# A change to a kernel

A Trainium2 kernel in Tile. Each change is traced through the code before it is run; then its result is given, and at the end why.

## The inputs

From the reference program:

~~~python
kernel_name = 'mk_hybrid_d1_jaxref_r4_6a0e86'
~~~

The reference program's inputs, by name, type and shape:

~~~text
L0_attn_a_x: float32 [4, 1024, 256]
L0_attn_a_w_qkv: float32 [768, 256]
L0_attn_a_w_gated: float32 [256, 256]
L0_attn_a_w_proj: float32 [256, 256]
L0_attn_a_gn_weight: float32 [256]
L0_attn_a_gn_bias: float32 [256]
L0_attn_b_time_maa_x: float32 [256]
L0_attn_b_time_maa_wkvrg: float32 [5, 256]
L0_attn_b_tm_w1: float32 [256, 160]
L0_attn_b_tm_w2: float32 [5, 32, 256]
L0_attn_b_time_decay: float32 [256]
L0_attn_b_td_w1: float32 [256, 64]
L0_attn_b_td_w2: float32 [64, 256]
L0_attn_b_time_faaaa: float32 [16, 16]
L0_attn_b_Wr: float32 [256, 256]
L0_attn_b_Wk: float32 [256, 256]
L0_attn_b_Wv: float32 [256, 256]
L0_attn_b_Wg: float32 [256, 256]
L0_attn_b_Wo: float32 [256, 256]
L0_attn_b_ln_w: float32 [256]
L0_attn_b_ln_b: float32 [256]
L0_ffn_Wg: float32 [8, 256]
L0_ffn_bg: float32 [8]
L0_ffn_w1: float32 [8, 512, 256]
L0_ffn_w2: float32 [8, 256, 256]
~~~

## The kernel

This version passes the check below. Parts that the changes do not touch are left out, as marked.

~~~python
from contextlib import ExitStack
import numpy as np
import concourse.bass as bass
import concourse.tile as tile
from concourse import mybir
from concourse.ap import dram_disjoint_views
from concourse._compat import with_exitstack
F32 = mybir.dt.float32
I32 = mybir.dt.int32
AF = mybir.ActivationFunctionType
ALU = mybir.AluOpType
AX = mybir.AxisListType
P = 128
B, T, C = 4, 1024, 256
KC = C // P
BLK = 512
NB = T // BLK
NT = BLK // P
H, D = 16, 16
GH = P // D
E = 8
DFF = 512
EPS = 1e-5
NEG = -3.0e38
GRP = 4
NBLK = B * NB
HB = NBLK // 2
HT = HB * NT
NSL = 2 * HT + E - 1
O_ID = 0
O_KEY = O_ID + P
O_TRI = O_KEY + E
O_ALL = O_TRI + P
O_STEP = O_ALL + P
O_CHAIN = O_STEP + HT
O_NUM = O_CHAIN + HT * E
N_KEEP = O_NUM + NSL
O_CAUSAL = 0
O_GAMMA = O_CAUSAL + P
O_PAR = O_GAMMA + KC * P
N_RET = O_PAR + 2
N_AVG = P
O_PICK = 0
O_SEL = O_PICK + 4 * P
O_SUM = O_SEL + 4 * 32
N_CORE = O_SUM + P
O_CEN = 0
O_VAR = O_CEN + P
O_REP = O_VAR + KC * 32
N_TAIL = O_REP + KC * P
A_RET = N_KEEP
A_AVG = A_RET + N_RET
A_CORE = A_AVG + N_AVG
A_TAIL = A_CORE + N_CORE
N_CONST = A_TAIL + N_TAIL
V_GNW, V_GNB, V_MAAX, V_MAA, V_DECAY, V_U, V_LNW, V_LNB = 0, 1, 2, 3, 8, 9, 10, 11
N_VEC = 12
# ... lines 58 to 82 left out
):
    nc = tc.nc
    mm = nc.tensor.matmul
    F = bass.MemoryType.PSUM
    def pool(name, side="left"):
        return tc.alloc_tile_pool(name=name, bufs=1, side=side, reuse_waits="tile")
    def banks(name):
        return tc.alloc_tile_pool(name=name, bufs=1, space=F, reuse_waits="tile")
    keep = pool("keep")
    small = tc.alloc_tile_pool(name="small", bufs=4)
    ps = banks("ps")
    def psum(shape, name, tag="mm"):
        t = ps.tile([P, 512], F32, name=name, tag=tag, bufs=3 if tag == "mm" else 1)
        n = int(np.prod(shape[1:]))
        if len(shape) == 2:
            return t[:, :n]
        return t[:, :n].rearrange("p (a b) -> p a b", b=shape[2])
    cst = keep.tile([P, N_KEEP], F32, name="cst")
    nc.sync.dma_start(out=cst, in_=consts[:, 0:N_KEEP])
    res = {}
    def load_x(b):
        for k in range(NB):
            r = keep.tile([P, NT, C], F32, name=f"res{b}_{k}", tag=f"res{b}_{k}")
            nc.sync.dma_start(
                out=r, in_=x[b, k * BLK : (k + 1) * BLK, :].rearrange("(i p) c -> p i c", p=P)
            )
            res[b * NB + k] = r
    load_x(0)
    vec = keep.tile([P, KC, N_VEC], F32, name="vec")
    nc.sync.dma_start(out=vec, in_=vecs.rearrange("p (k n) -> p k n", k=KC))
    ident = cst[:, O_ID : O_ID + P]
    key = cst[:, O_KEY : O_KEY + E].unsqueeze(1).to_broadcast([P, HT, E])
    before = cst[:, O_TRI : O_TRI + P]
    every = cst[:, O_ALL : O_ALL + P]
    steps = cst[:, O_STEP : O_STEP + HT].unsqueeze(1).to_broadcast([P, E, HT])
    chain = cst[:, O_CHAIN : O_CHAIN + HT * E]
    number = cst[:, O_NUM : O_NUM + NSL]
    mhalf = keep.tile([P, NT], F32, name="mhalf")
    nc.gpsimd.memset(mhalf, -0.5)
    def weight(src, name, where):
        n = src.shape[1]
        t = where.tile([P, KC, n], F32, name=name)
        nc.sync.dma_start(out=t, in_=src.rearrange("(k p) n -> p k n", p=P))
        return t
    def inv_sqrt(o, var, n, name, scale=1.0):
        t = small.tile([P, n], F32, name=name, tag=f"var{n}", bufs=2)
        nc.gpsimd.tensor_scalar(t, var, scale, EPS, ALU.mult, ALU.add)
        nc.gpsimd.tensor_tensor(o, t, mhalf[:, :n], ALU.pow)
    def stats_of(r, rstd, shift, who):
        mv = small.tile([P, NT, 2], F32, name=f"{who}mv", tag="mv")
        for i in range(NT):
            st = small.tile([P, 6], F32, name=f"{who}st", tag="st")
            nc.vector.bn_stats(st, r[:, i, :])
            nc.vector.bn_aggr(mv[:, i, :], st)
        inv_sqrt(rstd, mv[:, :, 1], NT, f"{who}ve")
        nc.gpsimd.tensor_scalar(shift, mv[:, :, 0], -1.0, None, ALU.mult)
        nc.gpsimd.tensor_tensor(shift, shift, rstd, ALU.mult)
    def across(xn, n, out, who):
        tp = psum([P, 2 * KC, P], f"{who}xtp").rearrange("p (i k) t -> p i k t", k=KC)
        for i in range(2):
            for k in range(KC):
                nc.tensor.transpose(tp[:, i, k, :], xn(2 * n + i)[:, k * P : (k + 1) * P], ident)
        nc.scalar.copy(out.rearrange("p k (i t) -> p i k t", i=2), tp)
    def project_part(zT, w, r, i, who):
        op = psum([P, 2, C], f"{who}op")
        for n in range(2):
            for c in range(KC):
                mm(op[:, n, :], lhsT=zT[:, c, (i + n) * P : (i + n + 1) * P], rhs=w[:, c, :],
                   start=(c == 0), stop=(c == KC - 1))
        nc.vector.tensor_add(r[:, i : i + 2, :], op, r[:, i : i + 2, :])
    def retention(pt, pa, wide, wqkv, wgate, wproj):
        CH = T // P
        N = B * CH
# ... lines 156 to 160 left out
        for n in range(3):
            t = pa.tile([P, H, 2 * D], F32, name=f"a_vz{n}")
            nc.gpsimd.memset(t, 0.0)
            slots.append(t)
        def normed(bk):
            r = res[bk]
            rstd = small.tile([P, NT], F32, name="a_rstd", tag="rstd")
            shift = small.tile([P, NT], F32, name="a_shift", tag="shift")
            stats_of(r, rstd, shift, "a_")
            xn = pa.tile([P, NT, C], F32, name="a_xn", tag="a_xn", bufs=1)
            for i in range(NT):
                nc.vector.tensor_scalar(
                    xn[:, i, :], r[:, i, :], rstd[:, i : i + 1], shift[:, i : i + 1],
                    ALU.mult, ALU.add,
                )
            xns[bk] = xn
            xT[bk] = pa.tile([P, KC, BLK], F32, name="a_xT", tag="a_xT", bufs=3)
        def turned(bk, n):
            across(lambda i: xns[bk][:, i, :], n, xT[bk][:, :, 2 * n * P : (2 * n + 2) * P], "a_")
        def gate(bk, m):
            if m == 0:
                gT[bk] = pt.tile([P, KC, BLK], F32, name="a_gT", tag="a_gT", bufs=4)
            gp = psum([P, BLK], "a_gp")
            for c in range(KC):
                mm(gp, lhsT=wgate[:, c, m * P : (m + 1) * P], rhs=xT[bk][:, c, :],
                   start=(c == 0), stop=(c == KC - 1))
            nc.scalar.activation(gT[bk][:, m, :], gp, AF.Silu)
        tabs = {}
        def table(i):
            tabs[i] = pa.tile([P, 2, 2 * C], F32, name="tab", tag="tab", bufs=3)
            n = 4 * C
            nc.sync.dma_start(
                out=tabs[i],
                in_=rope[:, (i % CH) * n : (i % CH + 1) * n].rearrange("p (s n) -> p s n", s=2),
            )
        def products(i):
# ... lines 197 to 205 left out
            t1 = qk[i] = pa.tile([P, 2 * C], F32, name="a_t1", tag="a_t1", bufs=3)
            t2 = pa.tile([P, 2 * C], F32, name="a_t2", tag="a_t2", bufs=2)
            nc.vector.tensor_mul(t1, qkp, tabs[i][:, 0, :])
            nc.vector.tensor_mul(t2[:, 0::2], qkp[:, 1::2], tabs[i][:, 1, 0::2])
            nc.vector.tensor_mul(t2[:, 1::2], qkp[:, 0::2], tabs[i][:, 1, 1::2])
            nc.gpsimd.tensor_add(t1, t1, t2)
            vz[i] = slots[i % 3]
            pairs = vz[i].rearrange("p (j e) d -> p j (e d)", e=2)
            for e in range(2):
                nc.scalar.copy(
                    pairs[:, :, 3 * e * D : (3 * e + 1) * D],
                    vp.rearrange("p (j e d) -> p j e d", e=2, d=D)[:, :, e, :],
                )
        def turn(i):
            tp = psum([P, 2 * KC, P], "a_tp")
            for j in range(2 * KC):
                nc.tensor.transpose(tp[:, j, :], qk[i][:, j * P : (j + 1) * P], ident)
            kT[i] = pa.tile([P, KC, P], F32, name="a_kT", tag="a_kT", bufs=2)
            qm[i] = pa.tile([P, KC, 2, P], F32, name="a_qm", tag="a_qm", bufs=2)
            qT[i] = pa.tile([P, KC, P], F32, name="a_qT", tag="a_qT", bufs=2)
            nc.scalar.copy(kT[i], tp[:, KC : 2 * KC, :])
            nc.scalar.activation(qm[i][:, :, 0, :], tp[:, 0:KC, :], AF.Copy, scale=even)
            nc.scalar.activation(qm[i][:, :, 1, :], tp[:, 0:KC, :], AF.Copy, scale=odd)
            nc.scalar.copy(qT[i], tp[:, 0:KC, :])
        def scores(i):
            sp = wide.tile([P, 4, 4, P], F32, name="a_sp", tag="a_sp")
            for g in range(KC):
                for j in range(4):
                    rows = slice(32 * j, 32 * j + 32)
                    mm(sp[:, j, 2 * g : 2 * g + 2, :], lhsT=kT[i][rows, g, :],
                       rhs=qm[i][rows, g, :, :], start=True, stop=True)
            pts[i] = pa.tile([P, 4, 4, P], F32, name="a_pt", tag="a_pt", bufs=1)
            nc.vector.tensor_mul(
                pts[i].rearrange("p j n t -> p (j n) t"), sp.rearrange("p j n t -> p (j n) t"),
                causal.unsqueeze(1).to_broadcast([P, 16, P]),
            )
        def results(i):
            b, ch = divmod(i, CH)
            if ch == 0:
                yT[b] = pt.tile([P, KC, T], F32, name="a_yT", tag="a_yT", bufs=2)
            old = state.get(i - 1) if ch else None
            yp = psum([P, KC, P], "a_yp", "yp")
            for g in range(KC):
                for n in range(3):
                    if n == 0 and old is None:
                        continue
                    for j in range(4):
                        part = slice(32 * j, 32 * j + 32)
                        mm(yp[part, g, :],
                           lhsT=old[:, g, part] if n == 0 else vz[i][:, GH * g + 2 * j + n - 1, :],
                           rhs=qT[i][:, g, :] if n == 0 else pts[i][:, j, 2 * g + n - 1, :],
                           start=(n == (old is None)), stop=(n == 2), skip_group_check=True)
            nc.scalar.copy(yT[b][:, :, ch * P : (ch + 1) * P], yp)
            if ch == CH - 1:
                return
            kv = psum([P, KC, P], "a_kv")
            for g in range(KC):
                v = vz[i][:, GH * g : GH * (g + 1), :].rearrange("p (j e) d -> p j (e d)", e=2)
                for e in range(2):
                    mm(kv[:, g, :].rearrange("p (j e d) -> p j e d", e=2, d=D)[:, :, e, :],
                       lhsT=qk[i][:, C + g * P : C + (g + 1) * P],
                       rhs=v[:, :, 3 * e * D : (3 * e + 1) * D], start=True, stop=True)
            new = pa.tile([P, KC, P], F32, name="a_state", tag="a_state", bufs=2)
            if old is None:
                nc.vector.tensor_mul(new, kv, gamma)
            else:
                ssum = pa.tile([P, KC, P], F32, name="a_ssum", tag="a_ssum", bufs=2)
                nc.vector.tensor_add(ssum, kv, old)
                nc.gpsimd.tensor_mul(new, ssum, gamma)
            state[i] = new
        def spread_in(b):
            st = small.tile([P, KC, NB, 6], F32, name="a_stats", tag="a_stats", bufs=2)
            mv = small.tile([P, KC, 2], F32, name="a_gmv", tag="a_gmv", bufs=2)
            for g in range(KC):
                for k in range(NB):
                    nc.vector.bn_stats(st[:, g, k, :], yT[b][:, g, k * BLK : (k + 1) * BLK])
                nc.vector.bn_aggr(mv[:, g, :], st[:, g, :, :])
            stats[b] = mv
        def mean_of(b):
            mv = stats[b]
            mp = psum([P, KC], "a_mp")
            mm(mp, lhsT=avg, rhs=mv[:, :, 0], start=True, stop=True)
            mean = small.tile([P, KC], F32, name="a_mean", tag="a_mean", bufs=2)
            nc.vector.tensor_copy(mean, mp)
            dev = small.tile([P, KC], F32, name="a_dev", tag="a_dev", bufs=2)
            nc.vector.tensor_sub(dev, mv[:, :, 0], mean)
            nc.vector.tensor_mul(dev, dev, dev)
            spread = small.tile([P, KC], F32, name="a_spread", tag="a_spread", bufs=2)
            nc.vector.tensor_add(spread, dev, mv[:, :, 1])
            norm[b] = (mean, spread)
        def scale_of(b):
            mean, spread = norm[b]
            vp = psum([P, KC], "a_varp")
            mm(vp, lhsT=avg, rhs=spread, start=True, stop=True)
            var = small.tile([P, KC], F32, name="a_var", tag="a_var", bufs=2)
            nc.vector.tensor_copy(var, vp)
            rstd = small.tile([P, KC], F32, name="a_rs", tag="a_rs", bufs=2)
            inv_sqrt(rstd, var, KC, "a_gve")
            scale = small.tile([P, KC], F32, name="a_scale", tag="a_scale", bufs=2)
            nc.vector.tensor_mul(scale, rstd, vec[:, :, V_GNW])
            shift = small.tile([P, KC], F32, name="a_shift", tag="a_shift", bufs=2)
            nc.vector.tensor_mul(shift, mean, scale)
            nc.vector.tensor_sub(shift, vec[:, :, V_GNB], shift)
            for k in range(NB):
                bk = b * NB + k
                for g in range(KC):
                    yn = pt.tile([P, BLK], F32, name="a_yn", tag="a_yn", bufs=2)
                    nc.scalar.activation(
                        yn, yT[b][:, g, k * BLK : (k + 1) * BLK], AF.Identity,
                        scale=scale[:, g : g + 1], bias=shift[:, g : g + 1],
                    )
                    nc.gpsimd.tensor_mul(gT[bk][:, g, :], yn, gT[bk][:, g, :])
        def plan(step, f, *a):
            fill[max(step, 0)].append((f, a))
# ... lines 320 to 333 left out
        def begin():
            table(0)
            table(1)
            normed(0)
            turned(0, 0)
            turned(0, 1)
            normed(1)
            products(0)
            products(1)
            turn(0)
        def rest(i):
            for f, a in fill[i]:
                f(*a)
# ... lines 347 to 361 left out
    class Half:
        def __init__(self, layer, half):
            self.layer, self.half = layer, half
            self.xg, self.yg, self.ev, self.xt, self.act, self.aT = {}, {}, {}, {}, {}, {}
            self.rows = {}
        def sm(self, shape, name, dt=F32, bufs=1):
            return ph.tile(shape, dt, name=name, tag=name, bufs=bufs)
        def block(self, n):
            if n == 0:
                self.logit = self.sm([P, HT, E], "m_logit")
                self.rstd = self.sm([P, HT], "m_rstd", bufs=2)
                self.shift = self.sm([P, HT], "m_shift", bufs=2)
            cols = slice(n * NT, (n + 1) * NT)
            stats_of(res[HB * self.half + n], self.rstd[:, cols], self.shift[:, cols], "m_")
        def normed(self, i, tag, bufs):
            xn = ph.tile([P, C], F32, name=tag, tag=tag, bufs=bufs)
            nc.scalar.activation(
                xn, res[HB * self.half + i // NT][:, i % NT, :], AF.Identity,
                scale=self.rstd[:, i : i + 1], bias=self.shift[:, i : i + 1],
            )
            return xn
        def logits(self, n):
            tT = ph.tile([P, KC, BLK], F32, name="m_tT", tag="m_tT", bufs=1)
# ... lines 385 to 395 left out
            )
        def route(self):
            if not hasattr(self, "pieces"):
                self.pieces = self.routing()
            next(self.pieces, None)
        def routing(self):
            sm, logit = self.sm, self.logit
            def wide(t):
                return t.unsqueeze(2).to_broadcast([P, HT, E])
# ... lines 405 to 438 left out
            mm(rp[:, 0, :], lhsT=before, rhs=both, start=True, stop=True)
            mm(rp[:, 1, :], lhsT=every, rhs=both, start=True, stop=True)
            yield
            cnt = sm([P, E, HT], "m_cnt")
            nc.vector.tensor_copy(cnt, rp[:, 1, :].rearrange("p (i e) -> p e i", e=E))
            run = sm([P, E, HT], "m_run")
            nc.vector.tensor_tensor_scan(
                run.rearrange("p e i -> p (e i)"), chain, cnt.rearrange("p e i -> p (e i)"), 0.0,
                ALU.mult, ALU.add,
            )
            more = sm([P, E, HT], "m_more")
# ... lines 450 to 454 left out
            first = sm([P, E], "m_first")
            nc.vector.tensor_tensor_scan(first, every[:, 0:E], tiles, 0.0, ALU.mult, ALU.add)
            nc.vector.tensor_sub(first, first, tiles)
            yield
            off = sm([P, E, HT], "m_off")
            nc.vector.tensor_sub(off, run, cnt)
            nc.vector.scalar_tensor_tensor(
                off, first.unsqueeze(2).to_broadcast([P, E, HT]), float(P), off, ALU.mult, ALU.add
            )
            slot = sm([P, HT, E], "m_slot")
# ... lines 465 to 469 left out
            for n in range(2):
# ... lines 471 to 473 left out
                nc.vector.tensor_reduce(f, s, AX.X, ALU.add)
                a = sm([P, HT], f"m_at{n}", I32, bufs=2)
                nc.vector.tensor_copy(a, f)
                self.at.append(a)
# ... lines 478 to 484 left out
            nc.vector.tensor_reduce(of, reach, AX.X, ALU.add)
            self.ofi = sm([P, NSL], "m_ofi", I32, bufs=2)
            nc.vector.tensor_copy(self.ofi, of)
        def send(self, i):
            xn = self.normed(i, "m_row", 6)
            for n in range(2):
                nc.gpsimd.indirect_dma_start(
                    out=xg_views[self.half][2 * i + n][:, :],
                    out_offset=bass.IndirectOffsetOnAxis(ap=self.at[n][:, i : i + 1], axis=0),
                    in_=xn, in_offset=None,
                )
        def fetch(self, j):
            if j % GRP == 0:
                n = min(GRP, NSL - j)
                t = px.tile([P, GRP, C], F32, name="m_xg", tag="m_xg", bufs=2)
# ... lines 500 to 505 left out
            tp = px2.tile([P, KC, P], F32, name="m_xtp", tag="m_xtp", bufs=2)
# ... lines 507 to 510 left out
            self.xt[j] = px.tile([P, KC, P], F32, name="m_xt", tag="m_xt", bufs=2)
            nc.scalar.copy(self.xt[j], tp)
        def up(self, j):
            hp = psum([P, DFF], "m_hp")
            for c in range(KC):
                mm(hp, lhsT=self.xt[j][:, c, :],
                   rhs=w1a[:, bass.ds(self.ev[j], 1), c, :].rearrange("p o n -> p (o n)"),
                   start=(c == 0), stop=(c == KC - 1))
            sg = px.tile([P, C], F32, name="m_sg", tag="m_sg", bufs=2)
            nc.scalar.activation(sg, hp[:, 0:C], AF.Silu)
            self.act[j] = px.tile([P, C], F32, name="m_a", tag="m_a", bufs=2)
            nc.vector.tensor_mul(self.act[j], hp[:, C : 2 * C], sg)
        def turn(self, j):
            tp = px2.tile([P, KC, P], F32, name="m_atp", tag="m_atp", bufs=2)
            for c in range(KC):
                nc.tensor.transpose(tp[:, c, :], self.act[j][:, c * P : (c + 1) * P], ident)
            self.aT[j] = px.tile([P, KC, P], F32, name="m_aT", tag="m_aT", bufs=2)
            nc.vector.tensor_copy(self.aT[j], tp)
        def down(self, j):
# ... lines 530 to 534 left out
            if j % GRP == 0:
                self.yg[j // GRP] = px.tile([P, GRP, C], F32, name="m_yg", tag="m_yg", bufs=2)
            t = self.yg[j // GRP]
            nc.scalar.copy(t[:, j % GRP, :], op)
            if j % GRP == GRP - 1 or j == NSL - 1:
                j0, n = j - j % GRP, j % GRP + 1
# ... lines 541 to 545 left out
        def expert(self, j):
            self.ev[j] = nc.tensor.value_load(
                self.ofi[0:1, j : j + 1], min_val=0, max_val=E - 1)
        def tiles(self, extra):
            self.fetch(0)
            self.expert(0)
            for j in range(NSL + 1):
                if j + 1 < NSL:
                    self.fetch(j + 1)
                if j > 0:
                    self.turn(j - 1)
                if j < NSL:
                    self.up(j)
# ... lines 559 to 564 left out
        def ask(self, i):
            for n in range(2):
                y = self.rows[i, n] = ph.tile([P, C], F32, name="m_row", tag="m_row", bufs=6)
                nc.gpsimd.indirect_dma_start(
                    out=y[:, :], out_offset=None, in_=yg_all[self.half][:, :],
                    in_offset=bass.IndirectOffsetOnAxis(ap=self.at[n][:, i : i + 1], axis=0),
                )
        def take(self, i):
            bk = HB * self.half + i // NT
            r = res[bk][:, i % NT, :]
            for n in range(2):
                nc.vector.scalar_tensor_tensor(
                    r, self.rows[i, n], self.share[n][:, i : i + 1], r, ALU.mult, ALU.add
                )
            if self.layer == 1 and i % NT == NT - 1:
# ... lines 580 to 584 left out
    def rwkv(pi, w):
        st = [dict() for _ in range(NBLK)]
        def half(where, name, bufs=2):
            return where.tile([P, BLK], F32, name=name, tag=name, bufs=bufs)
        def full(where, name, bufs=2, n=BLK):
            return where.tile([P, KC, n], F32, name=name, tag=name, bufs=bufs)
        def normed(j):
            d = st[j]
            r = res[j]
            rstd = small.tile([P, NT], F32, name="w_rstd", tag="rstd")
            shift = small.tile([P, NT], F32, name="w_shift", tag="shift")
            stats_of(r, rstd, shift, "w_")
            xn = d["xn"] = pi.tile([P, NT, C], F32, name="w_xn", tag="w_xn", bufs=1)
            for i in range(NT):
                nc.scalar.activation(xn[:, i, :], r[:, i, :], AF.Identity,
                                     scale=rstd[:, i : i + 1], bias=shift[:, i : i + 1])
            xT = d["xT"] = full(pi, "w_xT", n=BLK + 1)
            if j % NB == 0:
                nc.gpsimd.memset(xT[:, :, 0:1], 0.0)
            else:
                nc.gpsimd.tensor_copy(xT[:, :, 0:1], st[j - 1]["xT"][:, :, BLK : BLK + 1])
        def turn(j):
            d = st[j]
            xT = d["xT"]
            for n in range(2):
                across(lambda i: d["xn"][:, i, :], n,
                       xT[:, :, 1 + 2 * n * P : 1 + (2 * n + 2) * P], "w_")
            d["now"] = xT[:, :, 1 : BLK + 1]
            d["sx"] = full(pi, "w_sx", 1)
            nc.gpsimd.tensor_sub(d["sx"], xT[:, :, 0:BLK], d["now"])
        def mix(j, part):
            d = st[j]
            if part == 0:
                dst, lo, n = half(pi, "w_m0", 1), 0, P
            else:
                dst, lo, n = pi.tile([32, BLK], F32, name="w_m1", tag="w_m1", bufs=1), P, 32
            d["m", part] = dst
            mp = psum([P, BLK], "w_mp")
            for c in range(KC):
                mm(mp[:n, :], lhsT=w["tm_now"][:, c, lo : lo + n], rhs=d["now"][:, c, :],
                   start=(c == 0), stop=False)
            for c in range(KC):
                mm(mp[:n, :], lhsT=w["tm_old"][:, c, lo : lo + n], rhs=d["xT"][:, c, 0:BLK],
                   start=False, stop=(c == KC - 1))
            nc.scalar.activation(dst, mp[:n, :], AF.Tanh)
        def deltas(j, parts):
            d = st[j]
            dps = []
            def product(f, c):
                rows = slice(32 * f, 32 * f + 32) if f < 4 else slice(0, 32)
                wt, m = (w["tm_w2a"], d["m", 0]) if f < 4 else (w["tm_w2b"], d["m", 1])
                dp = psum([P, BLK], "w_dp")
                mm(dp, lhsT=wt[rows, c * P : (c + 1) * P], rhs=m[rows, :], start=True, stop=True)
                dps.append((f, c, dp))
            def mixed():
                for f, c, dp in dps:
                    if c == 0:
                        d["xf", f] = full(pi, "w_xf", 4)
                    xf = d["xf", f]
                    nc.vector.scalar_tensor_tensor(
                        xf[:, c, :], dp, vec[:, c, V_MAA + f : V_MAA + f + 1], d["sx"][:, c, :],
                        ALU.add, ALU.mult,
                    )
                    nc.gpsimd.tensor_add(xf[:, c, :], xf[:, c, :], d["now"][:, c, :])
            return [lambda f=f, c=c: product(f, c) for f, c in parts], mixed
        def decay(j):
            d = st[j]
            tp = psum([P, BLK], "w_twp")
            for c in range(KC):
                mm(tp[:64, :], lhsT=w["td_w1"][:, c, :], rhs=d["xf", 0][:, c, :],
                   start=(c == 0), stop=(c == KC - 1))
            d["tw"] = half(pi, "w_tw", 1)
            nc.scalar.activation(d["tw"][:64, :], tp[:64, :], AF.Tanh)
        def decay2(j):
            d = st[j]
            wT = d["wT"] = full(pcs, "w_wT")
            for m in range(KC):
                wp = psum([P, BLK], "w_wp")
                mm(wp, lhsT=w["td_w2"][:, m * P : (m + 1) * P], rhs=d["tw"][:64, :],
                   start=True, stop=True)
                ew = half(pi, "w_ew", 1)
                nc.scalar.activation(ew, wp, AF.Exp, bias=vec[:, m, V_DECAY : V_DECAY + 1])
                nc.scalar.activation(wT[:, m, :], ew, AF.Exp, scale=-1.0)
        def projected(j, n, f):
            d = st[j]
            o = d[n] = full(pct if n == "g" else pcs, f"w_{n}T")
            for m in range(KC):
                pp = psum([P, BLK], "w_pp")
                for c in range(KC):
                    mm(pp, lhsT=w[n][:, c, m * P : (m + 1) * P], rhs=d["xf", f][:, c, :],
                       start=(c == 0), stop=(c == KC - 1))
                if n == "g":
                    nc.scalar.activation(o[:, m, :], pp, AF.Silu)
                else:
                    nc.scalar.copy(o[:, m, :], pp)
            if n == "r":
                d["rk"] = full(pcs, "w_rk", 1)
                nc.gpsimd.tensor_mul(d["rk"], d["k"], o)
        def own(j, g):
            d = st[j]
            cp = psum([P, BLK], "w_cp")
            mm(cp, lhsT=w["sum"][:, g, :], rhs=d["rk"][:, g, :], start=True, stop=True)
            d["bonus", g] = half(pcs, "w_bonus", 1)
            nc.vector.tensor_mul(d["bonus", g], cp, d["v"][:, g, :])
        def fill(j, n, h, among=()):
            d = st[j]
            g, i = divmod(n, 4)
            vb = d["vb", n, h] = pvb.tile([P, 2, BLK], F32, name="w_vb", tag="w_vb", bufs=2)
            for q in range(2):
                rows = slice(32 * (2 * h + q), 32 * (2 * h + q) + 32)
                mm(vb[:, q, :], lhsT=w["pick"][rows, i, :], rhs=d["v"][rows, g, :],
                   start=True, stop=True)
                for f in among[q::2]:
                    f()
        def ready(j, n, h):
            d = st[j]
            s = d["s", n, h] = pcs.tile([P, 2, BLK + 1], F32, name="w_s", tag="w_s", bufs=6)
            if n == 0 and h == 0:
                d["carry"] = pcs.tile([P, 8, 4], F32, name="w_carry", tag="w_carry", bufs=2)
            if j % NB == 0:
                nc.gpsimd.memset(s[:, :, 0:1], 0.0)
            else:
                old = st[j - 1]["carry"][:, n, 2 * h : 2 * h + 2]
                nc.scalar.copy(s[:, :, 0:1], old.unsqueeze(2))
        def run(j, n, h):
            d = st[j]
# ... lines 711 to 713 left out
            for q in range(2):
                nc.vector.tensor_tensor_scan(
                    s[:, q, 1 : BLK + 1], d["wT"][:, g, :], vb[:, q, :],
                    0.0 if j % NB == 0 else st[j - 1]["carry"][:, n, 2 * h + q : 2 * h + q + 1],
                    ALU.mult, ALU.add,
                )
            nc.gpsimd.tensor_mul(
                s[:, :, 0:BLK], s[:, :, 0:BLK],
                d["r"][:, g, :].unsqueeze(1).to_broadcast([P, 2, BLK]),
            )
        def carried(j, n):
            d = st[j]
            if j % NB < NB - 1:
                for h in range(2):
                    nc.scalar.copy(d["carry"][:, n, 2 * h : 2 * h + 2].unsqueeze(2),
                                   d["s", n, h][:, :, BLK : BLK + 1])
        def sums(j, n):
            d = st[j]
            g, i = divmod(n, 4)
            if i == 0:
                d["yp", g] = psum([P, BLK], "w_yp", "yp")
                for q in range(4):
                    part = slice(32 * q, 32 * q + 32)
                    mm(d["yp", g][part, :], lhsT=ident[:, part], rhs=d["bonus", g],
                       start=True, stop=False, skip_group_check=True)
            for q in range(4):
                mm(d["yp", g][32 * q : 32 * q + 32, :], lhsT=w["sel"][:, i, :],
                   rhs=d["s", n, q // 2][:, q % 2, 0:BLK], start=False, stop=(i == 3),
                   skip_group_check=True)
            if i == 3:
                d["y", g] = half(pct, "w_y", 1)
                nc.scalar.copy(d["y", g], d["yp", g])
        def centre(j, g):
            d = st[j]
            if g == 0:
                d["cen"], d["sq"] = full(pct, "w_cen", 1), full(pct, "w_sq", 1)
            yc = psum([P, BLK], "w_yc")
            mm(yc, lhsT=w["centre"], rhs=d["y", g], start=True, stop=True)
            nc.scalar.copy(d["cen"][:, g, :], yc)
            nc.scalar.activation(d["sq"][:, g, :], yc, AF.Square)
        def spread(j):
            d = st[j]
            vp = psum([P, 4, P], "w_varp")
            for i in range(NT):
                for g in range(KC):
                    mm(vp[32 * i : 32 * i + 32, 0, :], lhsT=w["var"][:, g, :],
                       rhs=d["sq"][:, g, i * P : (i + 1) * P], start=(g == 0), stop=(g == KC - 1),
                       skip_group_check=True)
            d["rstd"] = w["rstd"]
            rsqrt(vp, pct, d["rstd"])
        def gated(j, g):
            d = st[j]
            if g == 0:
                d["z"] = full(pct, "w_sq", 1)
            rp = psum([P, BLK], "w_rp")
            mm(rp, lhsT=w["rep"][:, g, :], rhs=d["rstd"], start=True, stop=True)
            t = d["cen"][:, g, :]
            nc.vector.tensor_mul(t, t, rp)
            nc.scalar.activation(t, t, AF.Identity, scale=w["lnw"][:, g, :], bias=w["lnb"][:, g, :])
            nc.gpsimd.tensor_mul(d["z"][:, g, :], t, d["g"][:, g, :])
        def out_part(j, i):
            project_part(st[j]["z"], w["o"], res[j], i, "w_")
        def both(j, parts):
            products, mixed = deltas(j, parts)
            for f in products:
                f()
            mixed()
        first = [
            [(0, normed)],
            [(0, turn)],
            [(0, mix, 0), (0, mix, 1)],
            [(0, both, [(0, 0), (0, 1)])],
            [(0, both, [(1, 0), (1, 1)])],
            [(0, both, [(2, 0), (2, 1)]), (0, decay), (1, normed)],
            [(0, both, [(3, 0), (3, 1)]), (1, turn)],
            [],
            [(0, decay2), (0, projected, "v", 2), (0, projected, "k", 1),
             (0, both, [(4, 0), (4, 1)])],
            [(0, projected, "r", 3)],
        ]
        given = {
            (1, 1): [(0, 0), (1, 0)],
            (2, 1): [(0, 1), (1, 1)],
            (3, 0): [(2, 0), (3, 0)],
            (4, 0): [(2, 1), (3, 1)],
            (5, 1): [(4, 0), (4, 1)],
        }
        amid = {
            0: [(1, mix, 0)],
            1: [(0, projected, "g", 4)],
            2: [(1, mix, 1)],
            3: [(1, decay)],
            4: [(1, decay2)],
            5: [(1, projected, "k", 1), (2, normed)],
            6: [(1, projected, "v", 2)],
            7: [(1, projected, "r", 3)],
        }
        late = {
            0: [(0, own, 0)],
            1: [(-1, centre, 1)],
            2: [(-1, spread)],
            3: [(-1, gated, 0), (-1, gated, 1), (0, own, 1)],
            4: [(-1, out_part, 0)],
            5: [(-1, out_part, 2), (0, centre, 0)],
            6: [(2, turn)],
            7: [],
        }
        def do(parts, j):
            for dj, f, *a in parts:
                if 0 <= j + dj < NBLK:
                    f(j + dj, *a)
        def prepare(n):
            do(first[n], 0)
        def step(j, n):
            def filled(jn, nn, h):
                parts = given.get((n, h)) if j + 1 < NBLK else None
                products, mixed = deltas(j + 1, parts) if parts else ((), None)
                if jn < NBLK:
                    fill(jn, nn, h, products)
                if mixed:
                    mixed()
            following = (j, n + 1) if n < 7 else (j + 1, 0)
            if j == 0 and n == 0:
                for h in range(2):
# ... lines 838 to 843 left out
            filled(*following, 0)
            if following[0] < NBLK:
                for h in range(2):
                    ready(*following, h)
            do(late[n], j)
            if n > 0:
                carried(j, n - 1)
                sums(j, n - 1)
            elif j > 0:
                carried(j - 1, 7)
                sums(j - 1, 7)
        def finish(n):
            if n == 0:
                sums(NBLK - 1, 7)
            else:
                do([p for p in late[n] if p[0] == -1], NBLK)
        return prepare, step, finish
    def rsqrt(v, pool, out):
        nc.vector.tensor_scalar_add(v[:, 1, :], v[:, 0, :], EPS)
        x = pool.tile([P, P], F32, name="q_x", tag="q_x", bufs=2)
        nc.scalar.copy(x, v[:, 1, :])
        nc.vector.tensor_single_scalar(
            v[:, 2, :].bitcast(I32), v[:, 1, :].bitcast(I32), 1, op=ALU.logical_shift_right)
        y = v[:, 3, :]
        nc.vector.tensor_scalar(
            y.bitcast(I32), v[:, 2, :].bitcast(I32), -1, 0x5F3759DF, ALU.mult, ALU.add)
        e = pool.tile([P, P], F32, name="q_e", tag="q_e", bufs=2)
        for last in (False, False, True):
            nc.vector.tensor_mul(e, x, y)
            nc.vector.scalar_tensor_tensor(e, e, -0.5, y, ALU.mult, ALU.mult)
            if not last:
                nc.vector.scalar_tensor_tensor(y, e, 1.5, y, ALU.add, ALU.mult)
        for i in range(4):
            rows = slice(32 * i, 32 * i + 32)
            nc.vector.scalar_tensor_tensor(
                out[rows, i * P : (i + 1) * P], e[rows, :], 1.5, y[rows, :], ALU.add, ALU.mult
            )
    def rwkv_inputs(pi):
        w = {n: weight(s, f"w_{n}", pi) for n, s in
             (("tm_old", tm_w1), ("td_w1", td_w1), ("k", w_k), ("r", w_r))}
        w["tm_now"] = pi.tile([P, KC, 5 * 32], F32, name="w_tm_now")
        nc.vector.tensor_copy(w["tm_now"], w["tm_old"])
        for c in range(KC):
            nc.vector.tensor_scalar_mul(
                w["tm_old"][:, c, :], w["tm_old"][:, c, :], vec[:, c, V_MAAX : V_MAAX + 1])
        nc.vector.tensor_sub(w["tm_now"], w["tm_now"], w["tm_old"])
        w["tm_w2a"] = pi.tile([P, C], F32, name="tm_w2a")
        nc.sync.dma_start(out=w["tm_w2a"], in_=tm_w2[0:P, :])
        w["tm_w2b"] = pi.tile([32, C], F32, name="tm_w2b")
        nc.sync.dma_start(out=w["tm_w2b"], in_=tm_w2[P : P + 32, :])
        w["td_w2"] = pi.tile([64, C], F32, name="td_w2")
        nc.sync.dma_start(out=w["td_w2"], in_=td_w2)
        for n, src in (("v", w_v), ("g", w_g)):
            t = pi.tile([P, KC, C], F32, name=f"w_{n}")
            flat = pi.tile([P, KC, C], F32, name=f"w_{n}0", tag="w_xf", bufs=4)
            nc.sync.dma_start(out=flat, in_=src.rearrange("(k p) n -> p k n", p=P))
            for c in range(KC):
                for g in range(KC):
                    nc.gpsimd.tensor_copy(
                        t[:, c, g * P : (g + 1) * P].rearrange("p (q i h) -> p q i h", q=4, i=4),
                        flat[:, c, g * P : (g + 1) * P].rearrange(
# ... lines 905 to 908 left out
    def rwkv_rest(w):
        core = pcs.tile([P, N_CORE], F32, name="core_c")
        nc.sync.dma_start(out=core, in_=consts[:, A_CORE:A_TAIL])
        after = pct.tile([P, N_TAIL], F32, name="tail_c")
        nc.sync.dma_start(out=after, in_=consts[:, A_TAIL:N_CONST])
        def cols(t, o, n, k=None):
            t = t[:, o : o + n * (k or 1)]
            return t if k is None else t.rearrange("p (k n) -> p k n", k=k)
        w["pick"], w["sel"] = cols(core, O_PICK, P, 4), cols(core, O_SEL, 32, 4)
        w["sum"], w["centre"] = cols(core, O_SUM, P), cols(after, O_CEN, P)
        w["var"], w["rep"] = cols(after, O_VAR, 32, KC), cols(after, O_REP, P, KC)
        w["o"] = pct.tile([P, KC, C], F32, name="w_o")
        ln = pct.tile([P, KC, N_VEC], F32, name="w_ln")
# ... lines 922 to 933 left out
        w["rstd"] = pct.tile([P, BLK], F32, name="w_rstd")
        nc.gpsimd.memset(w["rstd"], 0.0)
        total = w["sum"]
        w["sum"] = pcs.tile([P, KC, P], F32, name="w_sum")
        for g in range(KC):
            nc.vector.tensor_scalar_mul(w["sum"][:, g, :], total, vec[:, g, V_U : V_U + 1])
    xg_all = [tc.dram_tile([NSL * P, C], F32, name=f"xg_all{h}") for h in range(2)]
    yg_all = [tc.dram_tile([NSL * P, C], F32, name=f"yg_all{h}") for h in range(2)]
    xg_views = [dram_disjoint_views(t, 2 * HT) for t in xg_all]
    wr = weight(router, "wr", keep)
    bias = keep.tile([P, E], F32, name="bias")
    nc.sync.dma_start(out=bias, in_=router_b.partition_broadcast(P))
    ph = pool("ph")
    def load_w1(where):
        w1a = where.tile([P, E, KC, DFF], F32, name="w1a")
        for e in range(E):
            nc.sync.dma_start(out=w1a[:, e, :, :], in_=w1[e].rearrange("(k p) n -> p k n", p=P))
        return w1a
    def load_w2(where):
        w2a = where.tile([P, E, KC, C], F32, name="w2a")
        for e in range(E):
            nc.sync.dma_start(out=w2a[:, e, :, :], in_=w2[e].rearrange("(k p) n -> p k n", p=P))
        return w2a
    ctx.enter_context(
        tc.manual_schedule(engines={mybir.EngineType.PE, mybir.EngineType.Activation}))
    moes = [[Half(n, h) for h in range(2)] for n in range(2)]
    pw1 = pool("pw1", "right")
    prt, prm = pool("prt"), pool("prm")
    wide = banks("wide")
    ret_c = prm.tile([P, N_RET], F32, name="ret_c")
# ... lines 964 to 966 left out
    avg = prt.tile([P, P], F32, name="avg")
# ... lines 968 to 973 left out
    zero = prm.tile([P, C], F32, name="zero")
    nc.gpsimd.memset(zero, 0.0)
    begin, step, rest = retention(prt, prm, wide, wqkv, wgate, wproj)
    begin()
    for b in range(1, B):
        load_x(b)
    CHUNKS = B * T // P
    PIECES = 6
    m = moes[0][0]
    for i in range(CHUNKS):
# ... lines 984 to 994 left out
        if i in (15, 17, 22, 24):
            m.block((15, 17, 22, 24).index(i))
        if i in (16, 18, 23, 25):
            m.logits((16, 18, 23, 25).index(i))
        if i == 26:
            for _ in range(PIECES):
                m.route()
        if i >= 27:
            for t in range(3 * (i - 27), min(3 * (i - 26), HT)):
                m.send(t)
        if i in (28, 30):
            moes[0][1].block((i - 28) // 2)
        if i in (29, 31):
            moes[0][1].logits((i - 29) // 2)
    m.send(HT - 1)
    prm.release()
    wide.release()
    des = tc.manual_schedule(engines={mybir.EngineType.DVE, mybir.EngineType.Pool})
    des.__enter__()
    pw1b = pool("pw1b", "right")
    w2a = load_w2(pw1b)
    px = pool("px", "right")
    px2 = banks("px2")
    extra = {}
    def add(j, f, *a):
        extra.setdefault(j, []).append((f, *a))
# ... lines 1021 to 1023 left out
    for n, j in ((2, 5), (3, 7)):
        add(j, m.block, n)
        add(j + 2, m.logits, n)
    for n in range(PIECES):
        add(10 + n, m.route)
    for i in range(HT):
        add(10 + PIECES + i, m.send, i)
    moes[0][0].tiles(extra)
    prt.release()
    pi = pool("pi")
    w = rwkv_inputs(pi)
    prepare, wstep, finish = rwkv(pi, w)
    extra = {}
    m = moes[0][0]
    for i in range(HT):
        add(2 + i, m.ask, i)
        add(4 + i, m.take, i)
    for n in range(8):
        add(10 + 3 * n, prepare, n)
    moes[0][1].tiles(extra)
    px2.release()
    px.release()
    pw1b.release()
    pw1.release()
    pct, pcs, pvb = pool("pct", "right"), pool("pcs", "right"), banks("pvb")
    rwkv_rest(w)
    for n in range(8, 10):
        prepare(n)
    back, next_a, next_b = moes[0][1], moes[1][0], moes[1][1]
    extra = {}
    for i in range(HT):
        add(i, back.ask, i)
        add(i + 2, back.take, i)
        add(46 + i, next_a.send, i)
    for n in range(2 * HB - 1):
        m = (next_a, next_b)[n // HB]
        add(8 * n + 14, m.block, n % HB)
        add(8 * n + 15, m.logits, n % HB)
    for n in range(PIECES):
        add(40 + n, next_a.route)
    for j in range(NBLK):
        for n in range(8):
            wstep(j, n)
            for f, *a in extra.get(8 * j + n, ()):
                f(*a)
            if j == NBLK - 1 and n == 1:
                pi.release()
                pw2 = pool("pw2")
                w1a, w2a = load_w1(pw2), load_w2(pw2)
    finish(0)
    pvb.release()
    pcs.release()
    px = pool("px", "right")
    px2 = banks("px2")
    extra = {}
    m = next_b
    for n in range(1, 6):
        add(n, finish, n)
    add(6, m.block, HB - 1)
    add(8, m.logits, HB - 1)
    for n in range(PIECES):
        add(9 + n, m.route)
    for i in range(HT):
        add(9 + PIECES + i, m.send, i)
    next_a.tiles(extra)
    extra = {}
    for i in range(HT):
        add(2 + i, next_a.ask, i)
        add(4 + i, next_a.take, i)
    next_b.tiles(extra)
    for i in range(HT):
        next_b.ask(i)
        next_b.take(i)
    des.__exit__(None, None, None)
    for p in (px2, px, pct, pw2, ph, ps, small, keep):
        p.release()
def rope_tables():
# ... lines 1101 to 1105 left out
    sv = ((half + f(0.4 * D)) / f(1.4 * D)).astype(f)
    scale = np.repeat(sv[None, :] ** ((t - T // 2) / f(512.0))[:, None], 2, axis=-1)
    freq, scale = freq.astype(np.float64), scale.astype(np.float64)
    gamma = (f(1.0) - f(2.0) ** (f(-5.0) - np.arange(H, dtype=f))).astype(np.float64)
    pos = np.arange(T) % P
    up = gamma[None, :] ** pos[:, None]
    sign = np.where(np.arange(D) % 2 == 0, -1.0, 1.0)
    out = np.empty((T, 2, 2, H, D), np.float64)
    for j, (s, g) in enumerate(((scale * D**-0.5, up), (1.0 / scale, 1.0 / up))):
        out[:, 0, j] = (np.cos(freq) * s)[:, None, :] * g[:, :, None]
        out[:, 1, j] = (np.sin(freq) * s * sign)[:, None, :] * g[:, :, None]
    out = out.reshape(T // P, P, 2 * 2 * C).transpose(1, 0, 2)
    return np.ascontiguousarray(out.reshape(P, -1).astype(f))
def constants():
    c = np.zeros((P, N_CONST), np.float32)
    i = np.arange(P)
    block = i[:, None] // D == i[None, :] // D
    c[:, O_ID : O_ID + P] = np.eye(P)
    c[:, O_KEY : O_KEY + E] = np.arange(E, 0, -1)
# ... lines 1125 to 1131 left out
    for g in range(KC):
        gamma = 1.0 - 2.0 ** (-5.0 - (GH * g + i // D))
        m[:, O_GAMMA + g * P : O_GAMMA + (g + 1) * P] = block * (gamma**P)[:, None]
    m[:, O_PAR] = (i // D) % 2 == 0
    m[:, O_PAR + 1] = (i // D) % 2 == 1
    c[:, A_AVG : A_AVG + P] = block / D
    m = c[:, A_CORE:]
    head, part = i % GH, i // GH % 4
# ... lines 1140 to 1154 left out
def kernel(**inputs):
# ... lines 1156 to 1183 left out
    }
    nc = bacc.Bacc("TRN2", target_bir_lowering=False, num_devices=1)
    arrays, args = {}, {}
    for name, v in given.items():
        v = np.ascontiguousarray(v)
        arrays[f"in_{name}"] = v
        args[name] = nc.dram_tensor(
            f"in_{name}", v.shape, mybir.dt.from_np(v.dtype), kind="ExternalInput"
        ).ap()
    args["out"] = nc.dram_tensor("out_0", (B, T, C), F32, kind="ExternalOutput").ap()
# ... lines 1194 to 1198 left out
~~~

## The check

Each version is built for the chip and then run in the instruction-level simulator with its race detector on. The run must end, and the outputs must be finite and agree with the reference within bounds. A version can fail by a data race, a semaphore race, a deadlock, NaN or inf, wrong values, a read of memory that it has not written, or a refusal by the build. The simulator fills memory that was never written with NaN and refuses most reads of bytes that still belong to an earlier tile. Tile gives a tile its slot at its first write; tiles of one tag take their slots in the order in which the code first writes them, while other ready work may be reordered; a deadlock over slots is found when the kernel is built.

## Change 1, to the kernel above

~~~diff
--- before.py
+++ after.py
@@ -119,6 +119,8 @@
     number = cst[:, O_NUM : O_NUM + NSL]
     mhalf = keep.tile([P, NT], F32, name="mhalf")
     nc.gpsimd.memset(mhalf, -0.5)
+    eps = keep.tile([P, 1], F32, name="eps")
+    nc.gpsimd.memset(eps, EPS)
     def weight(src, name, where):
         n = src.shape[1]
         t = where.tile([P, KC, n], F32, name=name)
@@ -640,12 +642,14 @@
                 for f, c, dp in dps:
                     if c == 0:
                         d["xf", f] = full(pi, "w_xf", 4)
-                    xf = d["xf", f]
-                    nc.vector.scalar_tensor_tensor(
-                        xf[:, c, :], dp, vec[:, c, V_MAA + f : V_MAA + f + 1], d["sx"][:, c, :],
-                        ALU.add, ALU.mult,
-                    )
-                    nc.gpsimd.tensor_add(xf[:, c, :], xf[:, c, :], d["now"][:, c, :])
+                    xf = d["xf", f][:, c, :]
+                    maa, sx = vec[:, c, V_MAA + f : V_MAA + f + 1], d["sx"][:, c, :]
+                    if f in (0, 2):
+                        nc.vector.scalar_tensor_tensor(xf, dp, maa, sx, ALU.add, ALU.mult)
+                    else:
+                        nc.scalar.activation(xf, dp, AF.Identity, bias=maa)
+                        nc.gpsimd.tensor_mul(xf, xf, sx)
+                    nc.gpsimd.tensor_add(xf, xf, d["now"][:, c, :])
             return [lambda f=f, c=c: product(f, c) for f, c in parts], mixed
         def decay(j):
             d = st[j]
@@ -785,18 +789,18 @@
             [(0, both, [(0, 0), (0, 1)])],
             [(0, both, [(1, 0), (1, 1)])],
             [(0, both, [(2, 0), (2, 1)]), (0, decay), (1, normed)],
-            [(0, both, [(3, 0), (3, 1)]), (1, turn)],
+            [(0, both, [(3, 0), (3, 1)])],
             [],
             [(0, decay2), (0, projected, "v", 2), (0, projected, "k", 1),
              (0, both, [(4, 0), (4, 1)])],
-            [(0, projected, "r", 3)],
+            [(0, projected, "r", 3), (1, turn)],
         ]
         given = {
             (1, 1): [(0, 0), (1, 0)],
             (2, 1): [(0, 1), (1, 1)],
             (3, 0): [(2, 0), (3, 0)],
             (4, 0): [(2, 1), (3, 1)],
-            (5, 1): [(4, 0), (4, 1)],
+            (6, 1): [(4, 0), (4, 1)],
         }
         amid = {
             0: [(1, mix, 0)],
@@ -812,10 +816,10 @@
             0: [(0, own, 0)],
             1: [(-1, centre, 1)],
             2: [(-1, spread)],
-            3: [(-1, gated, 0), (-1, gated, 1), (0, own, 1)],
-            4: [(-1, out_part, 0)],
-            5: [(-1, out_part, 2), (0, centre, 0)],
-            6: [(2, turn)],
+            3: [(-1, gated, 0), (0, own, 1)],
+            4: [(-1, gated, 1)],
+            5: [(-1, out_part, 0)],
+            6: [(-1, out_part, 2), (0, centre, 0), (2, turn)],
             7: [],
         }
         def do(parts, j):
@@ -859,20 +863,12 @@
                 do([p for p in late[n] if p[0] == -1], NBLK)
         return prepare, step, finish
     def rsqrt(v, pool, out):
-        nc.vector.tensor_scalar_add(v[:, 1, :], v[:, 0, :], EPS)
-        x = pool.tile([P, P], F32, name="q_x", tag="q_x", bufs=2)
-        nc.scalar.copy(x, v[:, 1, :])
-        nc.vector.tensor_single_scalar(
-            v[:, 2, :].bitcast(I32), v[:, 1, :].bitcast(I32), 1, op=ALU.logical_shift_right)
-        y = v[:, 3, :]
-        nc.vector.tensor_scalar(
-            y.bitcast(I32), v[:, 2, :].bitcast(I32), -1, 0x5F3759DF, ALU.mult, ALU.add)
+        y = pool.tile([P, P], F32, name="q_y", tag="q_y", bufs=2)
+        nc.scalar.activation(y, v[:, 0, :], AF.Ln, bias=eps)
+        nc.scalar.activation(y, y, AF.Exp, scale=-0.5)
         e = pool.tile([P, P], F32, name="q_e", tag="q_e", bufs=2)
-        for last in (False, False, True):
-            nc.vector.tensor_mul(e, x, y)
-            nc.vector.scalar_tensor_tensor(e, e, -0.5, y, ALU.mult, ALU.mult)
-            if not last:
-                nc.vector.scalar_tensor_tensor(y, e, 1.5, y, ALU.add, ALU.mult)
+        nc.vector.scalar_tensor_tensor(e, v[:, 0, :], EPS, y, ALU.add, ALU.mult)
+        nc.vector.scalar_tensor_tensor(e, e, -0.5, y, ALU.mult, ALU.mult)
         for i in range(4):
             rows = slice(32 * i, 32 * i + 32)
             nc.vector.scalar_tensor_tensor(
@@ -1054,13 +1050,13 @@
     for i in range(HT):
         add(i, back.ask, i)
         add(i + 2, back.take, i)
-        add(46 + i, next_a.send, i)
+        add(48 + i, next_a.send, i)
     for n in range(2 * HB - 1):
         m = (next_a, next_b)[n // HB]
-        add(8 * n + 14, m.block, n % HB)
-        add(8 * n + 15, m.logits, n % HB)
+        add(8 * n + 15, m.block, n % HB)
+        add(8 * n + 16, m.logits, n % HB)
     for n in range(PIECES):
-        add(40 + n, next_a.route)
+        add(42 + n, next_a.route)
     for j in range(NBLK):
         for n in range(8):
             wstep(j, n)
@@ -1077,8 +1073,8 @@
     px2 = banks("px2")
     extra = {}
     m = next_b
-    for n in range(1, 6):
-        add(n, finish, n)
+    for j, n in ((1, 1), (2, 2), (3, 3), (4, 4), (5, 5), (5, 6)):
+        add(j, finish, n)
     add(6, m.block, HB - 1)
     add(8, m.logits, HB - 1)
     for n in range(PIECES):
~~~

### Trace

1. The hunks in order.
- `eps`: a new `[P, 1]` tile in `keep`, memset by GpSimd.
- `mixed`: for f in 1, 3, 4 ScalarE reads `dp` from PSUM and writes `xf` with bias `maa`, and GpSimd multiplies by `sx`. For f 0 and 2 VectorE does it as before.
- `first`: `(1, turn)` moves from entry 6 to entry 9. `given`: the f = 4 products move from (5, 1) to (6, 1).
- `late`: `gated 1` moves to 4, `out_part 0` to 5, `out_part 2` and `centre 0` to 6 ahead of `(2, turn)`.
- `rsqrt`: Ln and Exp on ScalarE plus one Newton step. Tag `q_x` goes and `q_y` comes.
- Extras of the second layer: sends from 48, block at `8 * n + 15`, logits at `8 * n + 16`, route from 42.
- Tail: finish 1 to 6, with 5 and 6 both at tile 5.

2. `eps`: who writes it before the read? `nc.gpsimd.memset(eps, EPS)` covers all 128 partitions of its one column, and `rsqrt` reads it as a bias much later. The growth is 4 bytes of data, padded. `keep` is released last, so the tile is alive. Closed.

3. `mixed`: are the operands legal? `dp` is `[P, 512]` in PSUM, which ScalarE reads. GpSimd gets `xf`, `sx` and `now`, all SBUF; the Trainium skill's PSUM page bars GpSimd only from PSUM. `maa` is a `[P, 1]` column of `vec`. The value is (dp + maa) * sx + now either way. Closed.

4. `w_sx` has one buffer. Could GpSimd now wait on itself? At the start, sx[0] is read by f = 4 in `first[8]`, now with a GpSimd multiply. sx[1] is written by `tensor_sub` in `turn(1)`, now in `first[9]`, after it. In the loop, for step (j, 6), f = 4 of block j+1 reads sx[j+1] in `filled(..., 1)`, and `turn(j+2)` writes sx[j+2] in `late[6]`. Where the h = 1 call stands lies in left-out lines of `step`. Those lines end before the printed `filled(*following, 0)` and `do(late[n], j)`, so the call precedes the turn. On GpSimd's fixed order the multiply comes before the write.

5. `w_xf` has four buffers. The first writes in order for j are xf0 A, xf1 B, xf2 C, xf3 D, xf4 A. For j+1 they are xf0 B, xf1 C, xf2 D, xf3 A, xf4 B. xf3 of j+1, at (3, 0), waits for xf4 of j, read by `projected, "g", 4` in `amid[1]`. xf4 of j+1, now at (6, 1), waits for xf0 of j+1, read by `decay` in `amid[3]`. Both readers are issued earlier, so no cycle shows. The middle trip j = 3 repeats this. For j = 7, `given` is skipped by `j + 1 < NBLK`.

6. `late`: tag `w_sq` (one buffer) holds sq[j-1], then z[j-1], then sq[j]. z[j-1] is written by gated 0 at 3 and gated 1 at 4, and read by `out_part` at 5 and 6. In `late[6]`, `out_part 2` stands before `centre 0`, so the readers of z precede the Square write on PE and ScalarE. `w_cen` is last read by gated 1 at 4, before the write at 6. `w_y`: group 0 is written by `sums(j, 3)` in step (j, 4) and read at 6; group 1 is written in step (j+1, 0). Holds.

7. `rsqrt`: y = exp(-0.5 ln(v + EPS)), then e = (v + EPS) * y, e = -0.5 * e * y, out = (e + 1.5) * y. The signs agree with a Newton step. Each VectorE instruction has one PSUM tensor (`v[:, 0, :]`) at most. `spread` fills all four 32-row parts of that slice. The Trainium skill's ScalarE page says that a pass of the compiler back end puts a table load before every activation that needs one. Closed.

8. The extras. NB = 1024 / 512 = 2, NBLK = 4 * 2 = 8, HB = 4, HT = 16. The loop visits keys `8 * j + n` with j and n from 0 to 7, so 0 through 63.
- Sends: 48 + 15 = 63, inside.
- Route: 42 to 47, after logits 3 of `next_a` at 8 * 3 + 16 = 40, and before the sends at 48.
- Block n needs `out_part 2` of block n, at step 8(n+1) + 6 = 8n + 14. Block is at 8n + 15, one later. n = 0: 14 and 15.
- `next_b` block 0 (n = 4) is at 47 and its logits at 48, after the last route piece of `next_a`, so `m_logit` with one buffer turns over in order.

9. What of the last trip? `range(2 * HB - 1)` ends at n = 6. Block is at 48 + 15 = 63, visited. Logits is at 48 + 16 = 64. Is key 64 ever visited? `for f, *a in extra.get(8 * j + n, ())` stops at 63. The old constant gave 63, so it was visited.

10. Does anything later pick it up? After the loop come `finish(0)`, releases, new `px` and `px2`, and `extra = {}`, all printed. The new dictionary holds `add(6, m.block, HB - 1)` and `add(8, m.logits, HB - 1)`, which is index 3 only. So `next_b.logits(2)`, 6 % 4 = 2, is never called.

11. What does that leave? `self.logit` of `next_b` is `[P, HT, E]`, allocated in `block(0)`. The writing line of `logits` is left out, but the method takes block n, and no printed `block` line writes the tile: it only allocates it and runs `stats_of`. HT = 16 rows of four tiles, so rows 8 to 11 belong to logits(2). `routing` takes `logit = self.logit` with shapes `[P, HT, E]`, that is all 16 rows. Its reading lines are left out too, yet the counts over `[P, E, HT]` need every row. With one buffer for tag `m_logit`, the bytes there come from `next_a`'s tile, not from this tile's writes.

12. Tail, briefly: finish 4 does gated 1, 5 and 6 do the two `out_part` calls, with 5 before 6 in the list at tile 5. `m.block(3)` at tile 6 reads `res[7]` afterwards. `finish(6)` filters out `centre` and `turn`. Nothing wrong there.

13. Weighing: slots, order and arithmetic of the rebalanced block hold. The certain fault is the dropped call at key 64, independent of schedule. Route then reads rows 8 to 11 of `next_b`'s logit tile that this tile never had written. The forecast is a refused read of unwritten or earlier-tile bytes; NaN or wrong routing would be the less likely face of the same fault.

Verdict before the run: it reads memory that it has not written, or goes out of bounds (chance of passing: 4 in 100).

### Result

The version read memory that it had not written, or went out of bounds.

~~~text
RuntimeError: Attempt to read data for sbuf tensor m_logit_9675 (id: 1506) accessed memory that's potentially conflicting with
  - m_logit_7727 (line 370, id: 1218)
~~~

## Trying a fix

Steps 9 to 11 found this: key 64 is never visited. The refused read is of `m_logit_9675` (id 1506), `next_b`'s tile by that account; the conflicting bytes belong to `m_logit_7727` (line 370, id 1218), by the same account `next_a`'s. The call needs a visited key, 63 at most.

~~~diff
--- before.py
+++ after.py
@@ -1055,5 +1055,5 @@
         m = (next_a, next_b)[n // HB]
         add(8 * n + 15, m.block, n % HB)
-        add(8 * n + 16, m.logits, n % HB)
+        add(min(8 * n + 16, 8 * NBLK - 1), m.logits, n % HB)
     for n in range(PIECES):
         add(42 + n, next_a.route)
~~~

Only n = 6 changes: its logits run at key 63, appended after the block of the same key, so rstd and shift are produced first and all 16 rows get written. The kernel before the change also had this call at 63. Sends end at 63, and the tail's largest key, 30, is below NSL = 39. The remaining risk is the new shared step's engine order, or a numeric error in `rsqrt` that the refusal hid; both look small. Chance of passing: 91 in 100.

The patched version passed the check.

The pass confirms that a visited key cures the fault; no chip ran the patched version. Given up for n = 6 is the one-step gap between block and logits. "63 at most" binds the loop's dictionary alone: the tail has its own keys. "All 16 rows get written" rests on left-out lines of `logits`. `rsqrt` passed only together with the other hunks. No other printed key overruns.

## Why change 1 failed

The deciding rule is the check's: most reads of bytes that still belong to an earlier tile are refused, and this one was. A skipped dictionary entry raises no error of its own. Before the change, `8 * n + 15` protected these lines: its last key was the loop's last.

A chip would be harmed: by the code, four tiles' tokens would be routed by whatever the earlier tile left there, likely another half's logits (not run).

The trace in hindsight. Steps 9 and 10 decided it by arithmetic, and they hold. Step 11 rested on left-out lines of `logits` and `routing` for the row layout and the reading; the message confirms the read of bytes of an earlier `m_logit` tile, though not which half owned it. Step 4 rested on left-out lines of `step` for the h = 1 call. The pass of the patched version, with the other hunks kept, shows in the simulator that the moves in steps 3 to 7 and 12 hold together; none was tested alone.

To carry over. When a change shifts the keys under which work is scheduled in a dictionary, compute the smallest and the largest key and compare them with the first and the last that the consuming loop asks for. An entry outside them is dropped silently, so see whether a later dictionary registers that work again.
